# A change to a kernel

A Trainium2 kernel in raw Bass for eight cores. Each change is traced through the code before it is run; then its result is given, and at the end why.

## The inputs

From the reference program:

~~~python
kernel_name = 'mk_seq_postln_d1_jaxref_1024_1b75bf'
~~~

The reference program's inputs, by name, type and shape, before any split over the cores:

~~~text
L0_attn_x: float32 [8, 2048, 1024]
L0_attn_wq_w: float32 [1024, 1024]
L0_attn_wq_b: float32 [1024]
L0_attn_wk_w: float32 [1024, 1024]
L0_attn_wk_b: float32 [1024]
L0_attn_wv_w: float32 [1024, 1024]
L0_attn_wv_b: float32 [1024]
L0_attn_wo_w: float32 [1024, 1024]
L0_attn_wo_b: float32 [1024]
L0_ffn_wqkv: float32 [2, 1024, 1536]
L0_ffn_q_scale: float32 [2, 64]
L0_ffn_k_scale: float32 [2, 64]
L0_ffn_wo: float32 [2, 512, 1024]
L0_ffn_ln_g: float32 [2, 1024]
L0_ffn_ln_b: float32 [2, 1024]
L0_ffn_w1: float32 [2, 1024, 5460]
L0_ffn_b1: float32 [2, 5460]
L0_ffn_w2: float32 [2, 2730, 1024]
L0_ffn_b2: float32 [2, 1024]
~~~

## The kernel

This version passes the check below. Parts that the changes do not touch are left out, as marked.

~~~python
import contextlib
import collections
import itertools
import numpy as np
import ml_dtypes
import concourse.bass as bass
import concourse.mybir as mybir
from concourse.bass_utils import run_bass_kernel_spmd
F32 = mybir.dt.float32
BF16 = mybir.dt.bfloat16
AF = mybir.ActivationFunctionType
ALU = mybir.AluOpType
AX = mybir.AxisListType
BF = ml_dtypes.bfloat16
D = 1024
T = 2048
NT = T // 128
NF = D // 128
NP = 8
HD = 64
GSCALE = HD ** -0.5
LP = 4
WIN = 512
NW = T // WIN
HID = 2730
HIDP = 2816
NHC = HIDP // 128
QK_SCALE = 8.0
GOFF = 60.0
LOFF = 36.0
MASKED = -30000.0
SHUF_SWAP = [i ^ 1 for i in range(32)]
def _pair_perm():
    pp = np.empty(HD, np.int64)
    pp[0::2] = np.arange(32)
    pp[1::2] = np.arange(32) + 32
    return pp
def host_constants():
    c = {}
    c["ident"] = np.eye(128, dtype=np.float32).astype(BF)
    j = np.arange(32, dtype=np.float64)
    inv = 1.0 / (10000.0 ** (j / 32.0))
    t = np.arange(T, dtype=np.float64)
    ang = t[None, :] * inv[:, None]
    cos = np.cos(ang); sin = np.sin(ang)
    cos64 = np.empty((64, T)); sin64 = np.empty((64, T))
    cos64[0::2] = cos; cos64[1::2] = cos
    sin64[0::2] = -sin; sin64[1::2] = sin
    c["g_cos"] = np.tile(cos64, (2, 1)).astype(np.float32)
    c["g_sin"] = np.tile(sin64, (2, 1)).astype(np.float32)
# ... lines 51 to 57 left out
    def inter(even, odd):
        out = np.empty((64, T))
        out[0::2] = even; out[1::2] = odd
        return np.tile(out, (2, 1)).astype(np.float32)
# ... lines 62 to 75 left out
def prep_weights(inp):
    w = {}
    perm = _pair_perm()
    gperm = np.concatenate([perm + 64 * h for h in range(16)])
    def rows(a, k):
        m = a.shape[1]
        return np.ascontiguousarray(a.reshape(k, 128, m).transpose(1, 0, 2).reshape(128, k * m))
    def spread(v):
        return np.ascontiguousarray(np.broadcast_to(np.asarray(v).reshape(1, -1), (128, np.asarray(v).size)))
# ... lines 85 to 93 left out
    bk = np.asarray(inp["L0_attn_wk_b"])[gperm].reshape(NP, 128).T
    w["bqk"] = np.ascontiguousarray(np.concatenate([bq, bq[swap], bk, bk[swap]], axis=1))
    w["bv"] = spread(inp["L0_attn_wv_b"])
    w["bo"] = spread(inp["L0_attn_wo_b"])
    lperm = np.concatenate([perm + 64 * h for h in range(8)])
    for l in range(2):
        wqkv = np.asarray(inp["L0_ffn_wqkv"][l])
        w[f"l{l}_wqk"] = rows(np.concatenate([wqkv[:, 0:512][:, lperm], wqkv[:, 512:1024][:, lperm]], axis=1), NF)
        w[f"l{l}_wv"] = rows(wqkv[:, 1024:1536], NF)
        w[f"l{l}_wo"] = rows(np.asarray(inp["L0_ffn_wo"][l]), 4)
        qs = np.tile(np.asarray(inp["L0_ffn_q_scale"][l])[perm], 2)
        ks = np.tile(np.asarray(inp["L0_ffn_k_scale"][l])[perm], 2)
        w[f"l{l}_sc"] = np.ascontiguousarray(np.stack([qs, qs[swap], ks, ks[swap]], axis=1))
        w[f"l{l}_sr"] = spread(np.concatenate([np.asarray(inp["L0_ffn_q_scale"][l]), np.asarray(inp["L0_ffn_k_scale"][l])]))
        w[f"l{l}_lg"] = spread(inp["L0_ffn_ln_g"][l])
        w[f"l{l}_lb"] = spread(inp["L0_ffn_ln_b"][l])
        w1 = np.asarray(inp["L0_ffn_w1"][l]); b1 = np.asarray(inp["L0_ffn_b1"][l])
        a_w = np.zeros((D, HIDP), np.float32); a_w[:, :HID] = w1[:, :HID]
        g_w = np.zeros((D, HIDP), np.float32); g_w[:, :HID] = w1[:, HID:]
        a_b = np.zeros(HIDP, np.float32); a_b[:HID] = b1[:HID]
        g_b = np.zeros(HIDP, np.float32); g_b[:HID] = b1[HID:]
        w[f"l{l}_w1"] = np.stack([rows(np.concatenate([a_w[:, c * 128:(c + 1) * 128], g_w[:, c * 128:(c + 1) * 128]], axis=1), NF)
                                  for c in range(NHC)])
        w[f"l{l}_b1"] = np.ascontiguousarray(np.concatenate([a_b.reshape(NHC, 128).T, g_b.reshape(NHC, 128).T], axis=1))
        w2p = np.zeros((HIDP, D), np.float32)
        w2p[:HID] = np.asarray(inp["L0_ffn_w2"][l])
        w[f"l{l}_w2"] = rows(w2p, NHC)
        w[f"l{l}_b2"] = spread(inp["L0_ffn_b2"][l])
    return w
class Step:
    def __init__(self):
        self.tr = self.qk = self.nk = self.mlp = self.w2 = None
        self.av, self.segs, self.done, self.ex = [], [], [], []
MM = {"V": 8, "K": 8, "Q": 8, "s": 1, "W": 8, "X": 8, "v": 8, "k": 8, "q": 8, "o": 4, "h": 8, "Y": 8}
PAIR_JOBS = [("K", 0), ("K", 1), ("K", 2), ("s", 4), ("K", 3), ("s", 5), ("Q", 0), ("s", 6), ("Q", 1), ("s", 7),
             ("Q", 2), ("s", 0), ("Q", 3), ("s", 1), ("s", 2), ("s", 3)]
LAYER_TILES = [[(4, 0, 0, 512)], [(5, 128, 0, 384), (7, 384, 384, 128)], [(6, 256, 0, 256), (1, 0, 256, 256)],
               [(3, 0, 0, 512)], [(2, 0, 0, 384), (0, 0, 384, 128)]]
def layer_units(w):
    if w > 0:
        return LAYER_TILES
    return [LAYER_TILES[0], LAYER_TILES[1], LAYER_TILES[2][:1]]
class Plan:
    def __init__(self):
        self.steps, self.jobs, self.units, self.chunks = [], [], [], []
# ... lines 139 to 150 left out
        self.index = {j: g for g, j in enumerate(self.jobs)}
    def bank(self, job):
        if self.wide:
            self.turn = (self.turn + 1) % 4
            return 4 + self.turn
        return 13 - max(6, self.banks[-1]) if self.banks else 6
    def now(self):
        return len(self.steps)
    def push(self, kind, l, a, b, ready=0):
        self.queue.append((ready, (kind, l, a, b)))
        self.queue.sort(key=lambda j: 0 if j[1][0] in "hX" else 1 if j[1][0] == "o" else 2)
# ... lines 162 to 209 left out
    def mm_left(self):
        return sum(2 if j[0] in "hX" else MM[j[0]] for _, j in self.queue) + (self.open[2] - self.open[1] if self.open else 0)
# ... lines 212 to 226 left out
    def closed(self, n, now):
        kind, l, a, b = self.chunks[n]
        if kind == "g" and a == NP - 1:
            for t in range(4 * b, 4 * b + 4):
                for h in range(2):
                    self.push("W", 0, t, h, now + (8 if b < 3 else 6))
        elif kind == "l" and b == LP - 1 and a < NW - 1:
            for i in range(4):
                for h in range(2):
                    self.push("o", l, 4 * a + i, h, now + 3 + 4 * i)
# ... lines 237 to 289 left out
    def window_jobs(self, l, w):
        for c in range(LP):
            self.push("k", l, w, c)
            self.push("q", l, w, c)
            if c > 0 and c < 3:
                self.push("v", l, w, 2 * c - 2)
                self.push("v", l, w, 2 * c - 1)
    def norm(self, mm):
        if self.norms and self.norms[0][0] <= self.now():
            _, l, w, c = self.norms.pop(0)
            u = len(self.units)
            self.units.append((None, (l, w, c), False, False))
            self.later[self.now() + 1].append(("F", l, (w, c)))
            self.ended[("n", l, w, c)] = self.now()
            self.step(mm, nk=u)
# ... lines 305 to 337 left out
        for cc, b in first:
# ... lines 339 to 344 left out
        for cc, b in rest:
# ... lines 346 to 359 left out
    def unit_ready(self, l, w, c):
        need = ("n", l, w, c)
        if self.wide and self.open is not None or ("v", l, w, 3) not in self.ended:
            return False
        return need in self.ended and self.ended[need] + 2 < self.now()
class Sems:
    def __init__(self, nc, es):
        self.nc, self.es = nc, es
    def add(self, *names):
        for n in names:
            self.__setattr__(n, self.es.enter_context(self.nc.semaphore(n)))
# ... lines 371 to 373 left out
    def __init__(self):
        self.n = 0
    def up(self):
        self.n += 1
        return 1
def build_nc():
    nc = bass.Bass("TRN2", target_bir_lowering=False)
    X = nc.dram_tensor("x", [T, D], F32, kind="ExternalInput").ap()
    OUT = nc.dram_tensor("out", [T, D], F32, kind="ExternalOutput").ap()
    dins = {}
    def din(name, shape, dt=F32):
        dins[name] = nc.dram_tensor(name, list(shape), dt, kind="ExternalInput").ap()
# ... lines 386 to 398 left out
    spill_x2 = nc.dram_tensor("spill_x2", [T, D], F32, kind="Internal").ap()
    spill_x3 = nc.dram_tensor("spill_x3", [T, D], F32, kind="Internal").ap()
    spill_x1 = [nc.dram_tensor(f"spill_x1{l}", [T + 1, D], F32, kind="Internal").ap() for l in range(2)]
    plan = Plan()
    JOBS, INDEX, UNITS, CHUNKS, STEPS = plan.jobs, plan.index, plan.units, plan.chunks, plan.steps
    before, last, evicted, nv, ns = [], {}, [], 0, 0
    for g, job in enumerate(JOBS):
        before.append(last.get(plan.banks[g]))
        last[plan.banks[g]] = g
        if job[0] in "hY":
            ns += 1
            evicted.append(("S", ns))
        else:
            nv += 1
            evicted.append(("V", nv))
    lchunk = {c[1:]: n for n, c in enumerate(CHUNKS) if c[0] == "l"}
    gchunk = {c[2:]: n for n, c in enumerate(CHUNKS) if c[0] == "g"}
    NU = len(UNITS)
    units_of = [u for u, (n, i, f, z) in enumerate(UNITS) if f]
    sums_of = [u for u, (n, i, f, z) in enumerate(UNITS) if n is None]
    sum_unit = {UNITS[u][1]: u for u in sums_of}
    layer_u0 = [sum_unit[(l, 0, 0)] for l in range(2)]
    layer_u1 = [layer_u0[1], NU]
    valued = list(itertools.accumulate([0] + [int(n is not None) for n, i, f, z in UNITS]))
    wide_last = [[max(g for g, j in enumerate(JOBS) if j[1] == l and j[0] in "vkqWX" and plan.banks[g] == b)
                  for b in (4, 5)] for l in range(2)]
    mlp_order = [[st.mlp[1:] for st in STEPS if st.mlp is not None and st.mlp[0] == l] for l in range(2)]
    NM = len(mlp_order[0])
    def mlp_pair(i):
        if i < 9:
            return i % 3, i - 3 if i >= 3 else None
        p = (i - 9) % 4
        if i - 9 >= 4:
            return p, i - 4
        return p, 6 + p if p < 3 else None
    mlp_last = [max(i for i in range(NM) if mlp_pair(i)[0] == p) for p in range(4)]
    chunk_end = [[max(i for i, (cc, b) in enumerate(mlp_order[l]) if cc == c) for c in range(NHC)] for l in range(2)]
    es = contextlib.ExitStack()
    with es:
        KB = 1024
        base = 3
        arena = es.enter_context(nc.sbuf_tensor("ARENA", [128, (207 - base) * KB // 4], F32)).ap()
        s = Sems(nc, es)
        m = Mem()
        def at(kb, elems, dt, p0=0, pn=128):
            size = 4 if dt == F32 else 2
            e0 = int((kb - base) * KB) // size
            return arena.bitcast(dt)[p0:p0 + pn, e0:e0 + elems]
        def small(name, cols, dt=F32):
            return es.enter_context(nc.sbuf_tensor(name, [128, cols], dt)).ap()
# ... lines 449 to 452 left out
        b1c = small("b1_s", 2 * NHC)
# ... lines 454 to 465 left out
        PS = es.enter_context(nc.psum_tensor("PS", [128, 4096], F32)).ap()
        PSB = PS.bitcast(BF16)
        def bank(b, n=1):
            return PS[:, b * 512:(b + n) * 512]
        def bank16(b):
            return PSB[:, b * 1024:(b + 1) * 1024]
        m.XW = [at(3 + 8 * w, 4096, BF16).rearrange("p (c t) -> p c t", c=NF) for w in range(NW)]
# ... lines 473 to 506 left out
        m.SQL = [at(k, 512, BF16) for k in (179, 180, 129, 130)]
        m.HB = [at(163 + 2 * i, D, BF16) for i in range(2)]
        m.LG = at(167, D, F32)
        m.RI = at(199, D, F32)
        m.SR = [at(203 + i / 2, 128, F32) for i in range(2)]
        m.W1 = [at(35 + 4 * i, NF * 256, BF16) for i in range(4)]
        m.H2 = [[at(51 + 22 * b + c, 512, BF16) for c in range(NHC)] for b in range(NW)]
        m.W2 = at(139, NHC * D, BF16)
        m.XM = [at(183 + 4 * i, D, F32) for i in range(3)]
        m.B2 = at(195, D, F32)
        m.GL = [at(199 + 2 * i, 512, F32) for i in range(3)]
        m.XB2 = [at(199 + 2 * i, D, BF16) for i in range(2)]
        m.X2R = [at(35 + 4 * i, D, F32) for i in range(4)]
        s.add("D_id", "D_c", "D_cs", "D_bv", "D_x0", "D_x1", "D_x2", "D_x3", "D_qk0", "D_qk1", "D_wv0", "D_wv1", "D_wo", "D_bo",
              "D_z", "D_lw", "D_lo", "D_lc", "D_sc", "D_tab0", "D_tab1", "D_tab2", "D_xr0", "D_xr1", "D_xr2", "D_xr3",
              "D_st0", "D_st1", "D_st2", "D_st3", "D_sh0", "D_sh1", "D_sh2", "D_sh3", "D_b2", "D_w10", "D_w11", "D_w12", "D_w13",
              "D_w2", "D_mx0", "D_mx1", "D_mx2", "D_ms0", "D_ms1", "D_ms2", "D_y0", "D_y1", "D_y2", "D_y3",
              "T_tr", "T_pj", "T_qk", "T_av", "T_a", "T_g", "T_w2",
              "S_xt", "S_exp", "S_pj", "S_sq", "S_ri", "S_rc", "S_rs", "S_gg", "S_own", "S_gel", "S_xb",
              "V_cst", "V_xc", "V_pj", "V_ra", "V_rb", "V_ta", "V_kq", "V_oe", "V_rs", "V_rc", "V_ot", "V_own", "V_g", "V_mv", "V_ln",
              "V_x0", "V_lb", "V_h2", "V_w2",
              "P_one", "P_kq", "P_sq", "P_ot", "P_xr", "P_xb", "P_tab", "P_ab", "P_own", "P_lone")
        D_x = [s.D_x0, s.D_x1, s.D_x2, s.D_x3]
        D_qk = [s.D_qk0, s.D_qk1]
        D_wv = [s.D_wv0, s.D_wv1]
        D_tab = [s.D_tab0, s.D_tab1, s.D_tab2, s.D_tab1]
        D_xr = [s.D_xr0, s.D_xr1, s.D_xr2, s.D_xr3]
        D_st = [s.D_st0, s.D_st1, s.D_st2, s.D_st3]
        D_sh = [s.D_sh0, s.D_sh1, s.D_sh2, s.D_sh3]
        D_w1 = [s.D_w10, s.D_w11, s.D_w12, s.D_w13]
        D_mx = [s.D_mx0, s.D_mx1, s.D_mx2]
        D_ms = [s.D_ms0, s.D_ms1, s.D_ms2]
        D_y = [s.D_y0, s.D_y1, s.D_y2, s.D_y3]
        P4 = [at(111, D, BF16), at(199, D, BF16), at(205, D, BF16)]
        def exps(u):
            kind, l, a, b = CHUNKS[UNITS[u][0]]
            if valued[u] % 4 < 3:
                return m.P[valued[u] % 4]
            return P4[2 if kind == "l" else int(a >= 4)]
        def job_done(e, *job):
            e.wait_ge(s.T_pj, INDEX[job] + 1)
        def job_evicted(e, g):
            eng, n = evicted[g]
            if eng == "V":
                e.wait_ge(s.V_pj, n)
            else:
                e.wait_ge(s.S_pj, n)
        rope = {j: r for r, j in enumerate(j for j in JOBS if j[0] in "KQ")}
        rope_job = {r: j for j, r in rope.items()}
        def rope_index(p, idx):
            return rope[("Q", 0, p, idx) if idx < 4 else ("K", 0, p, idx - 4)]
        def lrope(l, w, r):
            return 32 * l + 8 * w + r
        def tab_ready(e, l, w):
            e.wait_ge(D_tab[w], 16 * ((2 * l + 1 + (w == 3)) if w % 2 else l + 1))
        def sums_used(e, n):
            if n < 32:
                e.wait_ge(s.P_ot, n + 1)
            else:
                e.wait_ge(s.V_ot, n - 31)
        def ln_index(stage, t):
            return 16 * stage + t
        def after_w2(e, l):
            e.wait_ge(s.T_w2, 16 * (l + 1))
        def sync_program(e):
# ... lines 572 to 598 left out
            for t in range(NT):
                e.wait_ge(s.V_ln, ln_index(0, t) + 1)
                e.dma_start(out=spill_x2[t * 128:(t + 1) * 128, :], in_=m.XR[t % 4]).then_inc(D_st[t % 4], 16)
                if t + 4 < NT:
                    e.wait_ge(s.P_xb, t + 1)
                    e.wait_ge(D_st[t % 4], 16 * (t // 4 + 1))
                    e.dma_start(out=m.XR[t % 4], in_=X[(t + 4) * 128:(t + 5) * 128, :]).then_inc(D_xr[t % 4], 16)
# ... lines 606 to 611 left out
        def sync_layer(e, l):
            if l == 0:
                job_done(e, "W", 0, 15, 1)
                e.wait_ge(s.P_xr, 16)
            else:
                after_w2(e, 0)
# ... lines 618 to 621 left out
            else:
                e.wait_ge(s.V_h2, NM)
            e.dma_start(out=m.LG, in_=dins[f"l{l}_lg"]).then_inc(s.D_lc, 16)
            e.dma_start(out=m.LB, in_=dins[f"l{l}_lb"]).then_inc(s.D_lc, 16)
            e.dma_start(out=b1c, in_=dins[f"l{l}_b1"]).then_inc(s.D_lc, 16)
            e.wait_ge(s.P_xb, 16)
            src = spill_x2 if l == 0 else spill_x3
            k0 = 4 + 4 * l
# ... lines 630 to 634 left out
            for w in range(NW):
                if w == 1:
                    e.wait_ge(s.P_ab, lrope(l, 1, 7) + 1)
                    e.dma_start(out=m.TAB[3], in_=dins["xpos"][3]).then_inc(D_tab[3], 16)
                for t in range(4 * w, 4 * w + 4):
# ... lines 640 to 658 left out
            for t in range(NT):
# ... lines 660 to 673 left out
                if l == 1 and t + 4 < NT:
                    e.wait_ge(s.P_xr, 32 + t + 1)
                    e.dma_start(out=m.X2R[t % 4], in_=spill_x2[(t + 4) * 128:(t + 5) * 128, :]).then_inc(D_y[t % 4], 16)
        def gpsimd_program(e):
            own, sq, xr, xb = Count(), Count(), Count(), Count()
            e.dma_start(out=m.WV[0], in_=dins["wv"][0]).then_inc(s.D_wv0, 16)
            e.dma_start(out=m.WQK[0], in_=dins["wqk"][0]).then_inc(s.D_qk0, 16)
            e.memset(m.Vall[:, :, 64:128], 1.0).then_inc(s.P_one, 1)
            normed = {}
            folded = []
# ... lines 684 to 686 left out
            for now, st in enumerate(STEPS):
# ... lines 688 to 696 left out
                if st.qk is not None:
# ... lines 698 to 701 left out
                    if kind == "g" and a == NP - 1 and b == 0 and i == 6:
                        for t in range(4):
                            e.wait_ge(s.D_bo, 16)
                            e.wait_ge(D_xr[t], 16)
                            e.tensor_tensor(m.XR[t], m.XR[t], m.BO, ALU.add).then_inc(s.P_xr, xr.up())
                    if kind == "l" and b == 0 and i == 0 and a < NW - 1 and (l, a + 1) not in folded:
                        folded.append((l, a + 1))
                        gpsimd_fold(e, l, a + 1)
                for g in st.done:
                    kind, l, a, b = JOBS[g]
                    if kind in "KQ":
# ... lines 713 to 715 left out
                        e.wait_ge(s.V_rb, r + 1)
                        e.tensor_tensor(dst, m.TA[r % 2], m.TB[r % 2], ALU.add).then_inc(s.P_kq, 1)
                        if r >= 4:
                            k0, _, p0, c0 = rope_job[r - 4]
                            job_done(e, "s", 0, p0, c0 + (4 if k0 == "K" else 0))
                        e.wait_ge(s.P_kq, r + 1)
                        e.tensor_tensor(m.SQ[r % 4], dst, dst, ALU.mult).then_inc(s.P_sq, sq.up())
                    elif kind in "kq":
                        r = lrope(l, a, 2 * b + (kind == "q"))
# ... lines 725 to 729 left out
                        job_evicted(e, g)
                        e.wait_ge(s.P_tab, 8 * l + 2 * (a + 1))
                        if r >= 4:
                            e.wait_ge(s.V_kq, r - 3)
                        e.tensor_tensor(m.TR[r % 4], m.TB[r % 2], tab, ALU.mult).then_inc(s.P_own, own.up())
                        e.wait_ge(s.P_own, own.n)
                        e.tensor_tensor(m.TR[r % 4], m.TA[r % 2], m.TR[r % 4], ALU.add).then_inc(s.P_ab, 1)
                        if r % 32 == 7:
                            e.wait_ge(s.P_ab, r + 1)
                            e.dma_start(out=m.LO, in_=dins[f"l{l}_wo"]).then_inc(s.D_lo, 16)
                    elif kind == "W" and b == 1 and a == 15:
# ... lines 741 to 743 left out
                    if kind == "q" and a == NW - 1 and b == LP - 1:
                        for cc in range(4):
                            e.wait_ge(s.T_pj, g + 1)
                            e.dma_start(out=m.W1[cc], in_=dins[f"l{l}_w1"][cc]).then_inc(D_w1[cc], 16)
                for n in (UNITS[u][0] for u in st.av if UNITS[u][3] and CHUNKS[UNITS[u][0]][0] == "g"):
                    wait = 6 if n < 31 else 1
                    for h in range(2):
                        normed.setdefault(now + wait + (2 * h if wait > 1 else 0), []).append((n, h))
                for n, h in normed.pop(now, []):
# ... lines 753 to 755 left out
                    if h == 0:
                        e.tensor_tensor(oa, m.RA[n % 2][0:64, :], m.R[n % 2][0:64, :], ALU.mult).then_inc(s.P_own, own.up())
                    else:
                        e.wait_ge(s.P_own, own.n)
                        e.wait_ge(s.P_sq, sq.n)
                        e.wait_ge(s.P_xr, xr.n)
                        e.wait_ge(s.P_xb, xb.n)
                        e.tensor_tensor(ob, m.RB[n % 2][64:128, :], m.R[n % 2][64:128, :], ALU.mult).then_inc(s.P_ot, 1)
                        e.wait_ge(s.P_ot, n + 1)
                for what, stage, t in st.ex:
                    if what == "L2" and stage == 0:
                        e.wait_ge(s.V_ln, ln_index(0, t) + 1)
                        if t >= 2:
                            job_done(e, "X", 0, t - 2, 0)
                        e.tensor_copy(m.XB[t % 2], m.XR[t % 4]).then_inc(s.P_xb, xb.up())
                        if t + 4 < NT:
                            added.setdefault(now + 3, []).append(t + 4)
                for t in added.pop(now, []):
                    e.wait_ge(D_xr[t % 4], 16 * (t // 4 + 1))
                    e.tensor_tensor(m.XR[t % 4], m.XR[t % 4], m.BO, ALU.add).then_inc(s.P_xr, xr.up())
                if st.mlp is not None:
                    l, cc, b = st.mlp
                    i = mtile[l]
                    mtile[l] += 1
                    if i >= 9 and b == 3 and i == chunk_end[l][cc] and w1_next[l] < NHC:
                        nx = w1_next[l]
                        w1_next[l] += 1
                        e.wait_ge(s.T_g, NM * l + chunk_end[l][nx - 4] + 1)
                        e.dma_start(out=m.W1[nx % 4], in_=dins[f"l{l}_w1"][nx]).then_inc(D_w1[nx % 4], 16)
                    if i >= 9 and i - 9 < NHC:
                        k = i - 9
                        job_done(e, "h", l, 15, 0)
                        e.wait_ge(s.P_ab, 32 * (l + 1))
                        e.dma_start(out=m.W2[:, k * D:(k + 1) * D], in_=dins[f"l{l}_w2"][:, k * D:(k + 1) * D]).then_inc(s.D_w2, 16)
                if st.w2 is not None:
                    l, t = st.w2
                    if t == 0:
                        e.wait_ge(s.D_b2, 16 * (l + 1))
                        if l == 0:
                            e.wait_ge(s.T_g, NM)
                            e.dma_start(out=m.LQK, in_=dins["l1_wqk"]).then_inc(s.D_lw, 16)
                    e.wait_ge(D_mx[t % 3], 16 * ((6 if t % 3 == 0 else 5) * l + t // 3 + 1))
                    if l == 0:
                        e.tensor_tensor(m.XM[t % 3], m.XM[t % 3], m.B2, ALU.add).then_inc(s.P_xr, 1)
                    else:
                        e.tensor_tensor(m.XM[t % 3], m.XM[t % 3], m.B2, ALU.add).then_inc(s.P_own, own.up())
                        e.wait_ge(D_y[t % 4], 16 * (t // 4 + 1))
                        e.wait_ge(s.P_own, own.n)
                        e.tensor_tensor(m.XM[t % 3], m.XM[t % 3], m.X2R[t % 4], ALU.add).then_inc(s.P_xr, 1)
                    if l == 0 and t == 5:
                        e.wait_ge(s.T_w2, 4)
                        e.dma_start(out=m.LV, in_=dins["l1_wv"]).then_inc(s.D_lw, 16)
                    if l == 0 and t == NT - 1:
                        gpsimd_layer(e, 1)
        def gpsimd_weights(e, p):
            if p + 2 < NP:
                job_done(e, "Q", 0, p, 3)
                e.dma_start(out=m.WQK[p % 2], in_=dins["wqk"][p + 2]).then_inc(D_qk[p % 2], 16)
            if p == 3:
                job_done(e, "V", 0, 15, 1)
                e.dma_start(out=m.WO, in_=dins["wo"]).then_inc(s.D_wo, 16)
            if p == 4:
                e.wait_ge(s.T_av, 256)
                e.dma_start(out=m.LQK, in_=dins["l0_wqk"]).then_inc(s.D_lw, 16)
                e.dma_start(out=m.LV, in_=dins["l0_wv"]).then_inc(s.D_lw, 16)
        def gpsimd_layer(e, l):
            if l == 1:
                after_w2(e, 0)
            gpsimd_fold(e, l, 0)
            for w in range(1 if l == 0 else 3):
                gpsimd_ones(e, w)
        def gpsimd_ones(e, w):
            for i in range(4):
                e.memset(m.vT[w][i].rearrange("p (q c) -> p q c", q=4)[:, :, 64:128], 1.0).then_inc(s.P_lone, 1)
        def gpsimd_fold(e, l, w):
            e.wait_ge(s.D_sc, 64)
            tab_ready(e, l, w)
            for k in (3, 1):
                tab = m.TAB[w][:, k * 512:(k + 1) * 512]
                e.tensor_scalar(tab, tab, sc[l][:, k:k + 1], None, ALU.mult).then_inc(s.P_tab, 1)
        def tensor_program(e):
            mtile = [0, 0]
# ... lines 838 to 862 left out
        def tensor_scores(e, u):
            n, i, first, final = UNITS[u]
            kind, l, a, b = CHUNKS[n]
            S = bank(2 * (u % 2), 2)
# ... lines 867 to 870 left out
            if kind == "g":
                if b == 0 and i == 0:
                    e.wait_ge(s.P_kq, 8 * a + 8)
                kt, q = m.KT[a % 2], m.QT[a % 2][:, b * 512:(b + 1) * 512]
                e.matmul(S[:, 0:512], kt[0:64, i * 128:(i + 1) * 128], q[0:64, :], start=True, stop=True)
# ... lines 876 to 892 left out
        def masked(w, i):
            if i == 0 or (i == 2 and w == 0):
                return [(0, 0, 128)]
            if i in (1, 2):
                return [(0, 0, 128), (384, 0 if i == 1 else 256, 128)]
            return [(384, 256, 128)] if i == 3 else [(256, 256, 256)]
        def tensor_sums(e, u):
            l, w, c = UNITS[u][1]
            S = bank(2 * (u % 2), 2)
            r = lrope(l, w, 2 * c)
            e.wait_ge(s.S_exp, u - 1)
            if u in layer_u0 and l == 1:
                e.wait_ge(s.V_w2, 16)
            e.wait_ge(s.S_sq, r + 2)
            e.matmul(S[:, 0:512], ones2, m.SQL[r % 4], start=True, stop=True)
            e.matmul(S[:, 512:1024], ones2, m.SQL[r % 4 + 1], start=True, stop=True).then_inc(s.T_qk, 1)
        def tensor_values(e, u):
            n, i, first, final = UNITS[u]
            kind, l, a, b = CHUNKS[n]
            P = exps(u)
# ... lines 913 to 917 left out
            if kind == "g":
                if first and b == 0:
                    g = INDEX[("V", 0, NT - 1, a // 4)]
                    job_evicted(e, g)
                    e.wait_ge(s.P_one, 1)
                e.wait_ge(s.S_exp, u + 1)
                for h in range(2):
# ... lines 925 to 927 left out
            else:
                if first and b == 0:
                    job_evicted(e, INDEX[("v", l, a, 3)])
                    e.wait_ge(s.P_lone, 12 * l + 4 * min(a + 1, 3))
                e.wait_ge(s.S_exp, u + 1)
                tiles = layer_units(a)[i]
# ... lines 934 to 940 left out
        def tensor_job(e, g, m0, m1):
# ... lines 942 to 969 left out
            elif kind == "s":
                r = rope_index(a, b)
                e.wait_ge(s.P_sq, r + 1)
                k = e.matmul(out, ones2, m.SQ[r % 4], start=True, stop=True)
            elif kind == "W":
                if m0 == 0:
                    e.wait_ge(s.P_ot, gchunk[(NP - 1, a // 4)] + 1)
                    e.wait_ge(s.D_wo, 16)
                for c in range(m0, m1):
                    k = e.matmul(out, m.OT[c][:, a * 128:(a + 1) * 128], m.WO[:, c * D + b * 512:c * D + (b + 1) * 512],
                                 start=c == 0, stop=c == 7)
            elif kind in "XhY":
                if m0 == 0:
                    if kind == "X":
                        e.wait_ge(s.P_xb, a + 1)
                    elif kind == "h":
                        e.wait_ge(s.V_ln, ln_index(l + 1, a) + 1)
                    else:
                        e.wait_ge(s.S_xb, a + 1)
                        if a < 2:
                            e.wait_ge(s.V_h2, NM)
                            e.wait_ge(s.S_gel, NM)
                src = {"X": m.XB, "h": m.HB, "Y": m.XB2}[kind][a % 2]
                for c in range(m0, m1):
# ... lines 994 to 1008 left out
                    sums_used(e, lchunk[(l, a // 4, LP - 1)])
                    e.wait_ge(s.D_lo, 16 * (l + 1))
                for c in range(m0, m1):
                    k = e.matmul(out, m.oT[(a // 4) % 2][c][:, (a % 4) * 128:(a % 4 + 1) * 128],
                                 m.LO[:, c * D + b * 512:c * D + (b + 1) * 512], start=c == 0, stop=c == 3)
            if m1 == MM[kind]:
                k.then_inc(s.T_pj, 1)
        def tensor_hidden(e, l, i, cc, b):
            p, prev = mlp_pair(i)
            if i < 3:
                e.wait_ge(s.S_exp, layer_u1[l])
                e.wait_ge(s.V_oe, lchunk[(l, NW - 1, LP - 1)] + 1)
            if i == 12:
                job_evicted(e, INDEX[("h", l, 14, 0)])
                job_evicted(e, INDEX[("h", l, 15, 0)])
            if b == 0 or i < 9 or cc < 3:
                e.wait_ge(D_w1[cc % 4], 16 * ((6 if cc % 4 < 2 else 5) * l + cc // 4 + 1))
            if i < 3:
                job_evicted(e, INDEX[("h", l, 4 * b + 3, 0)])
            if b == 3 and cc < 3:
                job_evicted(e, INDEX[("h", l, 15, 0)])
            for ag in range(2):
                if prev is not None and ag == 0:
                    e.wait_ge(s.V_h2, NM * l + prev + 1)
                elif prev is not None:
                    e.wait_ge(s.S_gel, NM * l + prev + 1)
                for c in range(NF):
                    k = e.matmul(bank(2 * p + ag), m.W1[cc % 4][:, c * 256 + ag * 128:c * 256 + ag * 128 + 128],
                                 m.XW[b][:, c, :], start=c == 0, stop=c == 7)
                k.then_inc(s.T_a if ag == 0 else s.T_g, 1)
        def tensor_output(e, l, t):
            if t == 0:
                e.wait_ge(s.D_w2, 16 * NHC * (l + 1))
                e.wait_ge(s.V_h2, NM * (l + 1))
            if t < 3:
                e.wait_ge(s.S_gel, NM * l + mlp_last[t] + 1)
                e.wait_ge(s.V_h2, NM * l + mlp_last[t] + 1)
            else:
                e.wait_ge(s.V_w2, 16 * l + t - 2)
            for cc in range(NHC):
                for h in range(2):
                    k = e.matmul(bank(2 * (t % 3) + h), m.H2[t // 4][cc][:, (t % 4) * 128:(t % 4 + 1) * 128],
                                 m.W2[:, cc * D + h * 512:cc * D + (h + 1) * 512], start=cc == 0, stop=cc == NHC - 1)
            k.then_inc(s.T_w2, 1)
        def vector_program(e):
            own = Count()
            guard = Count()
            mtile = [0, 0]
            sums, recips, outs = {}, {}, {}
            e.memset(tiny, 1e-30).then_inc(s.V_cst, 1)
            e.memset(eps, 1e-5).then_inc(s.V_cst, 1)
            for now, st in enumerate(STEPS):
                for i in ((0, 1, 2) if st.tr == 0 else () if st.tr is None or st.tr + 2 >= NT else (st.tr + 2,)):
                    e.wait_ge(D_x[i % 4], 16 * (i // 4 + 1))
                    if i >= 3:
                        e.wait_ge(s.T_tr, i - 2)
                    e.tensor_copy(m.XC[i % 3], m.XIN[i % 4]).then_inc(s.V_xc, 1)
                for n in outs.pop(now, []):
# ... lines 1067 to 1071 left out
                    e.tensor_tensor(m.oT[a % 2][b][64:128, :], m.RB[n % 2][64:128, :], m.R[n % 2][64:128, :],
                                    ALU.mult).then_inc(s.V_ot, 1)
                for u in (u for u in st.av if UNITS[u][3]):
                    n = UNITS[u][0]
                    e.wait_ge(s.T_av, valued[u] + 1)
                    if n >= 2:
                        sums_used(e, n - 2)
                    e.tensor_copy(m.RAB[n % 2], bank(4, 2)).then_inc(s.V_oe, 1)
                    if CHUNKS[n][0] == "l":
                        outs.setdefault(now + (1 if CHUNKS[n][2:] == (NW - 1, LP - 1) else 2), []).append(n)
# ... lines 1082 to 1101 left out
                for what, a, b in st.ex:
                    if what == "G1":
                        p = b
                        x = mx[p % 2]
                        e.wait_ge(s.V_pj, evicted[INDEX[("s", 0, p, 3)]][1])
                        e.reduce_max(mk, x[:, 4:8], axis=AX.X).then_inc(s.V_g, guard.up())
                        e.wait_ge(s.V_g, guard.n)
                        e.tensor_scalar(gprod, x[:, 0:4], mk, None, ALU.mult).then_inc(s.V_g, guard.up())
                        e.wait_ge(s.V_g, guard.n)
                        e.tensor_copy(gsw[0:64, :], gprod[64:128, :]).then_inc(s.V_g, guard.up())
                        e.tensor_copy(gsw[64:128, :], gprod[0:64, :]).then_inc(s.V_g, guard.up())
                        e.wait_ge(s.V_g, guard.n)
                        e.tensor_tensor(gc, gprod, gsw, ALU.max).then_inc(s.V_g, guard.up())
                    elif what == "G2":
                        e.wait_ge(s.S_gg, 2 * (b + 1))
                        e.tensor_scalar(gbias[b % 2], gc, -1.01 * GSCALE, GOFF, ALU.mult, ALU.add).then_inc(s.V_g, guard.up())
                    elif what == "F":
                        vector_final(e, a, *b)
                    elif what == "L1":
                        vector_mean(e, a, b, own)
                    elif what == "L2":
                        vector_norm(e, a, b, own)
                if st.mlp is not None:
                    l, cc, b = st.mlp
                    i = mtile[l]
                    mtile[l] += 1
                    j = NM * l + i
                    if i == 0:
                        e.wait_ge(s.D_lc, 48 * (l + 1))
                    e.wait_ge(s.S_gel, j + 1)
                    e.wait_ge(s.T_a, j + 1)
                    if i == 0:
                        job_done(e, "h", l, 11, 0)
                    e.scalar_tensor_tensor(m.H2[b][cc], bank(2 * mlp_pair(i)[0]), b1c[:, cc:cc + 1], m.GL[j % 3],
                                           ALU.add, ALU.mult).then_inc(s.V_h2, 1)
                if st.w2 is not None:
                    l, t = st.w2
                    e.wait_ge(s.T_w2, 16 * l + t + 1)
                    e.wait_ge(s.P_xr, 16 + 16 * l + t + 1)
                    e.tensor_tensor(m.XM[t % 3], bank(2 * (t % 3), 2), m.XM[t % 3], ALU.add).then_inc(s.V_w2, 1)
                    if l == 1:
                        e.wait_ge(s.V_w2, 16 + t + 1)
                        for h in range(2):
                            e.bn_stats(stats[t % 4][:, 6 * h:6 * h + 6], m.XM[t % 3][:, h * 512:(h + 1) * 512]).then_inc(s.V_own, own.up())
                    if l == 0 and t == NT - 1:
                        vector_layer(e, 1)
        def vector_layer(e, l):
            if l == 0:
                job_done(e, "Q", 0, NP - 1, 3)
            else:
                e.wait_ge(s.T_g, NM)
            e.memset(m.XW[0][:, 4:8, 0:1], 0.0).then_inc(s.V_x0, 1)
        def vector_bound(e, l, own):
            e.wait_ge(s.D_sc, 64)
            for k in range(2):
                e.reduce_max(lm[:, k:k + 1], m.SR[l][:, 64 * k:64 * k + 64], axis=AX.X,
                             apply_absolute_value=True).then_inc(s.V_own, own.up())
            e.wait_ge(s.V_own, own.n)
            e.tensor_tensor(lbias[l], lm[:, 0:1], lm[:, 1:2], ALU.mult).then_inc(s.V_own, own.up())
            e.wait_ge(s.V_own, own.n)
            e.tensor_scalar(lbias[l], lbias[l], -1.02 * QK_SCALE, LOFF, ALU.mult, ALU.add).then_inc(s.V_lb, 1)
        def vector_mean(e, stage, t, own):
            k = ln_index(stage, t)
            st = stats[t % 4]
            if stage in (1, 2):
                e.wait_ge(D_sh[t % 4], 16 * (4 * (stage - 1) + t // 4 + 1))
                e.bn_stats(st[:, 6:12], m.XR[t % 4][:, 512:1024]).then_inc(s.V_own, own.up())
            e.wait_ge(s.V_own, own.n)
            if k >= 4:
                e.wait_ge(s.V_ln, k - 3)
            e.bn_aggr(mv[t % 4], st).then_inc(s.V_mv, 1)
        def vector_norm(e, stage, t, own):
            k = ln_index(stage, t)
            e.wait_ge(s.S_rs, k + 1)
            if stage in (0, 3):
                z = m.XR[t % 4] if stage == 0 else m.XM[t % 3]
                e.scalar_tensor_tensor(nmr[t % 4], mv[t % 4][:, 0:1], -1.0, rstd[t % 4], ALU.mult, ALU.mult).then_inc(s.V_own, own.up())
                e.wait_ge(s.V_own, own.n)
                e.tensor_scalar(z, z, rstd[t % 4], nmr[t % 4], ALU.mult, ALU.add).then_inc(s.V_ln, 1)
                return
            l = stage - 1
            e.wait_ge(s.D_lc, 48 * (l + 1))
            e.wait_ge(s.V_ln, k)
            e.scalar_tensor_tensor(m.LNT, m.XR[t % 4], mv[t % 4][:, 0:1], m.LG, ALU.subtract, ALU.mult).then_inc(s.V_own, own.up())
            e.wait_ge(s.V_own, own.n)
            if t >= 2:
                job_done(e, "h", l, t - 2, 0)
            e.scalar_tensor_tensor(m.HB[t % 2], m.LNT, rstd[t % 4], m.LB, ALU.mult, ALU.add).then_inc(s.V_ln, 1)
        def vector_job(e, g, own):
            kind, l, a, b = JOBS[g]
# ... lines 1192 to 1196 left out
            if kind in "kq":
# ... lines 1198 to 1203 left out
                if r >= 2:
                    e.wait_ge(s.P_ab, r - 1)
                    e.wait_ge(s.S_sq, r - 1)
                e.scalar_tensor_tensor(m.TA[r % 2], src, sc[l][:, k:k + 1], tab, ALU.mult, ALU.mult).then_inc(s.V_ta, 1)
                e.stream_shuffle(m.TB[r % 2], src, SHUF_SWAP).then_inc(s.V_pj, 1)
                return
# ... lines 1210 to 1218 left out
            elif kind in "KQ":
# ... lines 1220 to 1224 left out
                if r >= 2:
                    e.wait_ge(s.P_kq, r - 1)
                e.scalar_tensor_tensor(m.TA[r % 2], src, bqk[:, b0:b0 + 1], m.COS[:, cols], ALU.add, ALU.mult).then_inc(s.V_ra, 1)
                e.stream_shuffle(m.TB[r % 2], src, SHUF_SWAP).then_inc(s.V_pj, 1)
                e.wait_ge(s.V_pj, evicted[g][1])
                e.scalar_tensor_tensor(m.TB[r % 2], m.TB[r % 2], bqk[:, b0 + 8:b0 + 9], m.SIN[:, cols],
                                       ALU.add, ALU.mult).then_inc(s.V_rb, 1)
            elif kind == "s":
                e.reduce_max(mx[a % 2][:, b:b + 1], src, axis=AX.X).then_inc(s.V_pj, 1)
            elif kind == "W":
                z = m.XR[a % 4][:, b * 512:(b + 1) * 512]
                e.wait_ge(s.P_xr, a + 1)
                e.tensor_tensor(z, src, z, ALU.add).then_inc(s.V_pj, 1)
                e.wait_ge(s.V_pj, evicted[g][1])
                e.bn_stats(stats[a % 4][:, 6 * b:6 * b + 6], z).then_inc(s.V_own, own.up())
            elif kind == "X":
# ... lines 1241 to 1245 left out
                if i < 3:
                    e.tensor_copy(m.XW[w][:, 4:8, i * 128 + 1:(i + 1) * 128 + 1], t3[:, 4:8, :]).then_inc(s.V_pj, 1)
                else:
                    if w < NW - 1:
# ... lines 1250 to 1257 left out
            elif kind == "o":
                z = m.XR[a % 4][:, b * 512:(b + 1) * 512]
                e.wait_ge(D_xr[a % 4], 16 * (4 + 4 * l + a // 4 + 1))
                e.tensor_tensor(z, src, z, ALU.add).then_inc(s.V_pj, 1)
                if b == 0:
                    e.wait_ge(s.V_pj, evicted[g][1])
                    e.bn_stats(stats[a % 4][:, 0:6], z).then_inc(s.V_own, own.up())
        def vector_final(e, l, w, c):
            e.wait_ge(s.S_ri, sums_of.index(sum_unit[(l, w, c)]) + 1)
            for i, dst in enumerate((m.kT[w % 3][c], m.qT[w % 2][c])):
                r = lrope(l, w, 2 * c + i)
                e.wait_ge(s.P_ab, r + 1)
                e.scalar_tensor_tensor(dst, m.RI[:, 512 * i:512 * i + 512], 1e12, m.TR[r % 4], ALU.min, ALU.mult).then_inc(s.V_kq, 1)
        def scalar_program(e):
            own = Count()
# ... lines 1273 to 1276 left out
            for st in STEPS:
                if st.tr is not None:
                    i = st.tr
                    e.wait_ge(s.T_tr, i + 1)
                    e.copy(m.XW[i // 4][:, :, (i % 4) * 128:(i % 4 + 1) * 128],
                           bank16(i % 2).rearrange("p (c t) -> p c t", c=NF)).then_inc(s.S_xt, 1)
                if st.qk is not None:
                    u = st.qk
# ... lines 1285 to 1299 left out
                    else:
# ... lines 1301 to 1307 left out
                        e.activation(exps(u).rearrange("p (h t) -> p h t", h=2)[:, :, 0:width],
                                     bank(2 * (u % 2), 2).rearrange("p (h t) -> p h t", h=2)[:, :, 0:width],
                                     AF.Exp, bias=lbias[l]).then_inc(s.S_exp, 1)
                if st.nk is not None:
                    u = st.nk
# ... lines 1313 to 1319 left out
                    e.wait_ge(s.T_qk, u + 1)
                    e.activation(m.RI, bank(2 * (u % 2), 2), AF.Ln, bias=tiny).then_inc(s.S_exp, 1)
                    e.wait_ge(s.S_exp, u + 1)
                    e.activation(m.RI, m.RI, AF.Exp, scale=-0.5).then_inc(s.S_ri, 1)
# ... lines 1324 to 1342 left out
                for what, a, b in st.ex:
                    if what == "G1":
                        e.wait_ge(s.V_g, 6 * b + 5)
                        e.activation(gc, gc, AF.Ln, bias=tiny).then_inc(s.S_gg, gg.up())
                        e.wait_ge(s.S_gg, gg.n)
                        e.activation(gc, gc, AF.Exp, scale=0.5).then_inc(s.S_gg, gg.up())
                    elif what == "L1":
                        k = ln_index(a, b)
                        e.wait_ge(s.V_mv, k + 1)
                        e.activation(rstd[b % 4], mv[b % 4][:, 1:2], AF.Ln, bias=eps).then_inc(s.S_own, own.up())
                        e.wait_ge(s.S_own, own.n)
                        e.activation(rstd[b % 4], rstd[b % 4], AF.Exp, scale=-0.5).then_inc(s.S_rs, 1)
                if st.mlp is not None:
                    l, cc, b = st.mlp
                    i = mtile[l]
                    mtile[l] += 1
                    j = NM * l + i
                    if i == 0:
                        e.wait_ge(s.D_lc, 48 * (l + 1))
                        e.wait_ge(s.V_kq, 32 * (l + 1))
                    e.wait_ge(s.T_g, j + 1)
                    if j >= 3:
                        e.wait_ge(s.V_h2, j - 2)
                    e.activation(m.GL[j % 3], bank(2 * mlp_pair(i)[0] + 1), AF.Gelu,
                                 bias=b1c[:, NHC + cc:NHC + cc + 1]).then_inc(s.S_gel, 1)
                if st.w2 is not None and st.w2[0] == 0:
                    l, t = st.w2
                    e.wait_ge(s.V_w2, t + 1)
                    if t < 2:
                        e.wait_ge(s.V_h2, NM)
                    else:
                        job_done(e, "Y", 0, t - 2, 0)
                    e.copy(m.XB2[t % 2], m.XM[t % 3]).then_inc(s.S_xb, 1)
        def scalar_job(e, g, own):
            kind, l, a, b = JOBS[g]
            src = bank(plan.banks[g])
            src16 = bank16(plan.banks[g])
            if kind not in "hY":
                return
            e.wait_ge(s.T_pj, g + 1)
            if kind == "h":
                w, i = divmod(a, 4)
                e.copy(m.XW[w][:, :, i * 128:(i + 1) * 128], src16.rearrange("p (c t) -> p c t", c=NF)).then_inc(s.S_pj, 1)
            else:
                w, i = divmod(a, 4)
                t3 = src16.rearrange("p (c t) -> p c t", c=NF)
                e.copy(m.XW[w][:, 0:4, i * 128:(i + 1) * 128], t3[:, 0:4, :])
                if i < 3:
                    e.copy(m.XW[w][:, 4:8, i * 128 + 1:(i + 1) * 128 + 1], t3[:, 4:8, :]).then_inc(s.S_pj, 1)
                else:
                    if w < NW - 1:
                        e.copy(m.XW[w + 1][:, 4:8, 0:1], t3[:, 4:8, 127:128])
                    e.copy(m.XW[w][:, 4:8, i * 128 + 1:(i + 1) * 128], t3[:, 4:8, 0:127]).then_inc(s.S_pj, 1)
        block = es.enter_context(nc.Block())
        block.sync(sync_program)
# ... lines 1398 to 1408 left out
    for core in range(8):
# ... lines 1410 to 1417 left out
~~~

## The check

Each version is built for the chip and then run in the instruction-level simulator with its race detector on. The run must end, and the outputs must be finite and agree with the reference within bounds. A version can fail by a data race, a semaphore race, a deadlock, NaN or inf, wrong values, a read of memory that it has not written, or a refusal by the build. The simulator fills memory that was never written with NaN and refuses most reads of bytes that still belong to an earlier tile. The race detector takes semaphore waits and drains, with what follows from them, as order. Queue order serves between TensorE's matmuls and transposes, except in the row-tile case below; on another engine it does not order a compute instruction's write after an earlier compute instruction's read, whatever the distance. It also counts as data races, when nothing orders them, two engines on one PSUM bank and 32-partition quadrant, reads included; two matmuls from different row tiles of one tiling mode into one bank and quadrant; and two Pool instructions in which different Q7 cores both read or both write the same 16 partitions, the cores being counted from each operand's start partition. A wait on an engine's compute instruction covers its earlier compute instructions. Most reads of SBUF or PSUM bytes last written under another tensor's name are refused, padding included.

## Change 1, to the kernel above

~~~diff
--- before.py
+++ after.py
@@ -25,6 +25,7 @@
 HID = 2730
 HIDP = 2816
 NHC = HIDP // 128
+HIDL = NHC - 1
 QK_SCALE = 8.0
 GOFF = 60.0
 LOFF = 36.0
@@ -112,9 +113,13 @@
         g_w = np.zeros((D, HIDP), np.float32); g_w[:, :HID] = w1[:, HID:]
         a_b = np.zeros(HIDP, np.float32); a_b[:HID] = b1[:HID]
         g_b = np.zeros(HIDP, np.float32); g_b[:HID] = b1[HID:]
-        w[f"l{l}_w1"] = np.stack([rows(np.concatenate([a_w[:, c * 128:(c + 1) * 128], g_w[:, c * 128:(c + 1) * 128]], axis=1), NF)
-                                  for c in range(NHC)])
-        w[f"l{l}_b1"] = np.ascontiguousarray(np.concatenate([a_b.reshape(NHC, 128).T, g_b.reshape(NHC, 128).T], axis=1))
+        w1c = [np.concatenate([a_w[:, c * 128:(c + 1) * 128], g_w[:, c * 128:(c + 1) * 128]], axis=1) for c in range(NHC)]
+        c = HIDL * 128
+        w1c[HIDL] = np.concatenate([a_w[:, c:c + 64], g_w[:, c:c + 64], np.zeros((D, 128), np.float32)], axis=1)
+        w[f"l{l}_w1"] = np.stack([rows(v, NF) for v in w1c])
+        b1c = np.concatenate([a_b.reshape(NHC, 128).T, g_b.reshape(NHC, 128).T], axis=1)
+        b1c[64:128, NHC + HIDL] = b1c[0:64, NHC + HIDL]
+        w[f"l{l}_b1"] = np.ascontiguousarray(b1c)
         w2p = np.zeros((HIDP, D), np.float32)
         w2p[:HID] = np.asarray(inp["L0_ffn_w2"][l])
         w[f"l{l}_w2"] = rows(w2p, NHC)
@@ -424,6 +429,7 @@
                   for b in (4, 5)] for l in range(2)]
     mlp_order = [[st.mlp[1:] for st in STEPS if st.mlp is not None and st.mlp[0] == l] for l in range(2)]
     NM = len(mlp_order[0])
+    NA = NM - 4
     def mlp_pair(i):
         if i < 9:
             return i % 3, i - 3 if i >= 3 else None
@@ -525,7 +531,7 @@
               "S_xt", "S_exp", "S_pj", "S_sq", "S_ri", "S_rc", "S_rs", "S_gg", "S_own", "S_gel", "S_xb",
               "V_cst", "V_xc", "V_pj", "V_ra", "V_rb", "V_ta", "V_kq", "V_oe", "V_rs", "V_rc", "V_ot", "V_own", "V_g", "V_mv", "V_ln",
               "V_x0", "V_lb", "V_h2", "V_w2",
-              "P_one", "P_kq", "P_sq", "P_ot", "P_xr", "P_xb", "P_tab", "P_ab", "P_own", "P_lone")
+              "P_hz", "P_one", "P_kq", "P_sq", "P_ot", "P_xr", "P_xb", "P_tab", "P_ab", "P_own", "P_lone")
         D_x = [s.D_x0, s.D_x1, s.D_x2, s.D_x3]
         D_qk = [s.D_qk0, s.D_qk1]
         D_wv = [s.D_wv0, s.D_wv1]
@@ -787,6 +793,9 @@
                         job_done(e, "h", l, 15, 0)
                         e.wait_ge(s.P_ab, 32 * (l + 1))
                         e.dma_start(out=m.W2[:, k * D:(k + 1) * D], in_=dins[f"l{l}_w2"][:, k * D:(k + 1) * D]).then_inc(s.D_w2, 16)
+                        if k == 0:
+                            for bb in range(NW):
+                                e.memset(m.H2[bb][HIDL], 0.0).then_inc(s.P_hz, 1)
                 if st.w2 is not None:
                     l, t = st.w2
                     if t == 0:
@@ -1027,6 +1036,12 @@
                 job_evicted(e, INDEX[("h", l, 4 * b + 3, 0)])
             if b == 3 and cc < 3:
                 job_evicted(e, INDEX[("h", l, 15, 0)])
+            if cc == HIDL:
+                e.wait_ge(s.V_h2, NM * l + prev + 1)
+                for c in range(NF):
+                    k = e.matmul(bank(2 * p), m.W1[cc % 4][:, c * 256:c * 256 + 128], m.XW[b][:, c, :], start=c == 0, stop=c == 7)
+                k.then_inc(s.T_g, 1)
+                return
             for ag in range(2):
                 if prev is not None and ag == 0:
                     e.wait_ge(s.V_h2, NM * l + prev + 1)
@@ -1129,7 +1144,12 @@
                     if i == 0:
                         e.wait_ge(s.D_lc, 48 * (l + 1))
                     e.wait_ge(s.S_gel, j + 1)
-                    e.wait_ge(s.T_a, j + 1)
+                    if cc == HIDL:
+                        e.wait_ge(s.P_hz, NW * (l + 1))
+                        e.scalar_tensor_tensor(m.H2[b][cc][0:64, :], bank(2 * mlp_pair(i)[0])[0:64, :], b1c[0:64, cc:cc + 1],
+                                               m.GL[j % 3][0:64, :], ALU.add, ALU.mult).then_inc(s.V_h2, 1)
+                        continue
+                    e.wait_ge(s.T_a, NA * l + i + 1)
                     if i == 0:
                         job_done(e, "h", l, 11, 0)
                     e.scalar_tensor_tensor(m.H2[b][cc], bank(2 * mlp_pair(i)[0]), b1c[:, cc:cc + 1], m.GL[j % 3],
@@ -1363,6 +1383,10 @@
                     e.wait_ge(s.T_g, j + 1)
                     if j >= 3:
                         e.wait_ge(s.V_h2, j - 2)
+                    if cc == HIDL:
+                        e.activation(m.GL[j % 3][0:64, :], bank(2 * mlp_pair(i)[0])[64:128, :], AF.Gelu,
+                                     bias=b1c[64:128, NHC + cc:NHC + cc + 1]).then_inc(s.S_gel, 1)
+                        continue
                     e.activation(m.GL[j % 3], bank(2 * mlp_pair(i)[0] + 1), AF.Gelu,
                                  bias=b1c[:, NHC + cc:NHC + cc + 1]).then_inc(s.S_gel, 1)
                 if st.w2 is not None and st.w2[0] == 0:
~~~

### Trace

1. The hunks, in order.
 - `HIDL = NHC - 1` is 21, since HIDP 2816 / 128 = 22.
 - `prep_weights` packs chunk 21 of w1 as 64 a-columns, 64 g-columns and 128 zero columns, and copies the g bias of chunk 21 into partitions 64 to 127.
 - `NA = NM - 4` is new.
 - Semaphore `P_hz` is new.
 - Pool at hidden tile i = 9 (k = 0) clears `m.H2[bb][21]` for four bb.
 - `tensor_hidden` for cc 21 runs one group of eight matmuls into bank 2p and raises `T_g` only.
 - Vector for cc 21 works on partitions 0:64 after `P_hz`, and the ordinary `T_a` wait becomes `NA * l + i + 1`.
 - Scalar for cc 21 reads bank 2p partitions 64:128 and writes GL partitions 0:64.

2. Host data. Chunk 21 begins at column 2688, and 2730 − 2688 = 42 real columns, fewer than 64, so none is lost. The width is 64 + 64 + 128 = 256, as for the other chunks, so `np.stack` and the W1 DMA keep their shape. The g bias sits in column NHC + 21 = 43 of 44; rows 0:64 are copied to 64:128, which do not overlap. The a bias in column 21 keeps rows 0:64. Partition q of the product is a[q] for q < 64 and g[q − 64] above, which is what the scalar slice expects.

3. Tile counts. There are 22 × 4 = 88 hidden tiles per layer, so NM = 88 and NA = 84. Chunk 21 contributes four tiles without a `T_a` increment, so layer 0 ends at 84. Vector waits 1 at i = 0, 43 at i = 42, and 85 at layer 1's i = 0. These are right if chunk 21 is last, at i = 84 to 87. The builder of that order is left out, but the printed constants agree: i < 9 covers three chunks, tiles after that load W1 in chunk order through `w1_next`, and the W1 slot of chunk 21 waits for chunk 17. No other printed line waits on `T_a`.

4. Could the single group overwrite a bank still being read? For i = 84, `mlp_pair` gives (84 − 9) % 4 = 3 and prev 80; for i = 85, 86, 87 the pairs are 0, 1, 2 with prev 81, 82, 83. The new branch waits `V_h2 >= NM * l + prev + 1`. Bank 2p was last read by Vector for tile prev, and that increment is exactly the one awaited. Bank 2p + 1 is not written, so dropping its `S_gel` wait loses nothing. The W1 wait stands before the early return: slot 21 % 4 = 1, with 16 × (6l + 6), and six loads per layer land in slot 1 (chunks 1, 5, 9, 13, 17, 21).

5. Scalar and Vector now share bank 2p. Scalar waits `T_g >= j + 1`, and `T_g` is still raised once per tile, so the count holds. It reads partitions 64:128; Vector reads 0:64 only after `S_gel >= j + 1`. They are ordered and lie in different quadrants as well, so no bank conflict arises. Vector no longer waits on `T_a`, but `S_gel` carries the `T_g` wait with it, so the matmul is ordered before its read.

6. Who writes these banks next? `tensor_output` at t = 0, 1, 2 waits both `S_gel` and `V_h2` for `mlp_last[t]`, that is i = 85, 86, 87, and at t = 0 for all of `V_h2`. Bank 6 (tile 84) goes to Y jobs, whose a < 2 case waits `V_h2` NM and `S_gel` NM. The new scalar reads of even banks are covered.

7. Operand legality. The activation takes 64 partitions from PSUM start 64 with the bias at start 64, and writes SBUF start 0. Each operand has its own start address with one channel count, as the Trainium skill's SBUF page puts it, so shifting by 64 is expressible; the kernel's `gsw[0:64, :]` from `gprod[64:128, :]` is a like shift on Vector. Vector's instruction has one PSUM tensor, and GL, H2 and the bias all start at 0. GL's half is written by Scalar before it is read, and reuse is guarded by `V_h2 >= j - 2`.

8. Zeros in H2. `tensor_output` reads all 128 partitions of `H2[..][21]`, while Vector now writes only 64. Rows 64:128 hold the Pool memset's zero, and w2's rows past 2730 are zero. Rows 42:64 get (0 + 0) × gelu(0) = 0. Vector waits `P_hz >= 4` or `8`, then raises `V_h2`; TensorE waits `V_h2 >= NM * (l + 1)`, so the memset precedes both the partial write and the read. Four increments per layer from one engine make those counts exact.

9. The riskier question: these bytes are now written at i = 9, not i = 84. The tiles are at 72, 94, 116 and 138 KB, each 1 KB. The last ends at 139, where W2 starts, so the DMA just issued is not touched. Before the memset Pool waits `job_done(e, "h", l, 15, 0)` and all its own `P_ab`. That h job waits `V_ln` of tile 15, which waits `S_rs` of tile 15; so TensorE, Vector and Scalar attention work is behind it. The spill traffic on XR is behind the `D_sh` wait in `vector_mean`. The full address map is left out, but printed later writers use 3 to 51 (XW, W1), other H2 chunks, W2 from 139, and XM, B2 and GL from 183 up. Layer 1's memset follows layer 0's W2 reads through layer 1's whole attention. No live user between i = 9 and 84 is visible.

10. Pool neighbours: the four memsets write disjoint ranges on all 128 partitions, each core in its own 16. Could `P_hz` stall anything? Pool at i = 9 waits only for what it waited for before, and Vector needs it 75 tiles later, so no cycle forms.

11. The `continue` in Vector and Scalar skips that step's remaining body, which is the `st.w2` block. This would matter if one Step held both an mlp tile of chunk 21 and a w2 tile. The step construction is left out. The printed code has w2's first tile wait for every hidden tile, which suits separate steps, so no skip is shown.

12. Forecast: no fault follows from the printed lines. The riskiest new access is the early memset of `H2[..][21]`, closed by `job_done(e, "h", l, 15, 0)` before it and `e.wait_ge(s.P_hz, NW * (l + 1))` after it. What doubt is left concerns the hidden address map and step composition. The version is expected to pass.

Verdict before the run: it passes the check (chance of passing: 83 in 100).

### Result

The version passed the check.

## Why change 1 passed

A near version failed with a data race:

~~~text
RaceCondition: Serialization hazard (Pool instruction with Q7 core 0 writing SBUF partitions 64-79 then Pool instruction with Q7 core 4 writing SBUF partitions 64-79): the earlier instruction is Pool instruction #337 and engine Pool is only synchronized with Pool instructions through #327 when the current instruction issues; two Q7 cores both reading, or both writing, the same 16 SBUF partitions at the same time can corrupt data and hang the Pool engine (seen on trn2 hardware). Make the Pool engine wait for the earlier instruction's completion before it issues the current one.
Earlier instruction:
[cut]
~~~

From that version to this one:

~~~diff
--- before.py
+++ after.py
@@ -796,5 +796,5 @@
                         if k == 0:
                             for bb in range(NW):
-                                e.memset(m.H2[bb][HIDL][64:128, :], 0.0).then_inc(s.P_hz, 1)
+                                e.memset(m.H2[bb][HIDL], 0.0).then_inc(s.P_hz, 1)
                 if st.w2 is not None:
                     l, t = st.w2
@@ -1056,5 +1056,4 @@
                 e.wait_ge(s.D_w2, 16 * NHC * (l + 1))
                 e.wait_ge(s.V_h2, NM * (l + 1))
-                e.wait_ge(s.P_hz, NW * (l + 1))
             if t < 3:
                 e.wait_ge(s.S_gel, NM * l + mlp_last[t] + 1)
@@ -1147,4 +1146,5 @@
                     e.wait_ge(s.S_gel, j + 1)
                     if cc == HIDL:
+                        e.wait_ge(s.P_hz, NW * (l + 1))
                         e.scalar_tensor_tensor(m.H2[b][cc][0:64, :], bank(2 * mlp_pair(i)[0])[0:64, :], b1c[0:64, cc:cc + 1],
                                                m.GL[j % 3][0:64, :], ALU.add, ALU.mult).then_inc(s.V_h2, 1)
~~~

The easiest place to break is the clearing of `m.H2[bb][HIDL]` on Pool. The passing version writes `e.memset(m.H2[bb][HIDL], 0.0)`, whose operand starts at partition 0, so core k writes partitions 16k to 16k+15, as the core does in the other Pool work that starts at partition 0.

The near version wrote `m.H2[bb][HIDL][64:128, :]`. Cores are counted from the operand's start partition, so core 0 then wrote partitions 64-79, which belong to core 4 in an instruction starting at 0. The message names exactly that pair: core 0, then core 4 in a later Pool instruction, both writing 64-79, with Pool synchronized only through #327 while the earlier one is #337. The memset is the only Pool line that differs between the two versions, and with it widened the hazard is gone, so #337 is one of the four memsets; the later instruction is cut. The rule is the message's. No `P_hz` wait on Pool separated them.

Widening the memset makes it overlap Vector's write of rows 0:64. `e.wait_ge(s.P_hz, NW * (l + 1))` before that write orders the two, and `V_h2` carries the order to `tensor_output`, so its own `P_hz` wait could go. The half-height Vector and Scalar operands are on other engines, outside this Pool rule.

On a chip. No chip run of this version is shown, and a pass in the simulator leaves that open.

The trace in hindsight. The forecast was right. Step 10 decided it: "on all 128 partitions, each core in its own 16" is the point on which the near version failed, though the step did not spell out the start-partition rule. Step 8 closed the overlap with Vector through `P_hz` and `V_h2`. The recounted numbers hold: 22 chunks, 42 real columns, 88 tiles, `NA` 84, `P_hz` 4 and 8, prev 80 to 83, six loads in slot 1. Steps 3, 9 and 11 leaned on left-out lines for chunk order, the address map and step composition; the pass settles these doubts for the simulator.

To carry over. When a Pool instruction on part of the partitions is added, count its Q7 cores from the operand's start partition and check every Pool instruction that Pool does not separate from it by a wait for the earlier one's completion or an explicit drain, whatever the distance, for another core on the same 16 partitions; if the operand is widened instead, check that a wait orders it before other engines' writes to the added rows.
